# A change to a kernel

A Trainium2 kernel in raw Bass. Each change is traced through the code before it is run; then its result is given, and at the end why.

## The inputs

From the reference program:

~~~python
kernel_name = 'mk_metaformer_d1_conv_nchw128_r2_7d71d3'
_drawn_inputs = setup_inputs
def setup_inputs(seed: int=0):
    np.random.seed(seed)
    _w = jnp.asarray
    def _rec_inputs():
        import jax
        import jax.numpy as jnp
        _gk = jax.random.key(seed)
        x = 7.22e-05 + 1 * jax.random.normal(jax.random.fold_in(_gk, 1), (16, 64, 32, 32), jnp.float32)
        return x
    x = _rec_inputs()
    def _L0_conv_setup():
        import jax, jax.numpy as jnp
        import numpy as np
        from jax import lax
        def _conv2d_nchw(x, w, pad_h):
            return lax.conv_general_dilated(x, w, window_strides=(1, 1), padding=((pad_h, pad_h), (0, 0)), dimension_numbers=('NCHW', 'OIHW', 'NCHW'))
        key = jax.random.key(seed)
        ks = jax.random.split(key, 7)
        B, C, S, W = (16, 64, 32, 32)
        NH = 64
        return {'image': jax.random.normal(ks[0], (B, C, S, W), dtype=jnp.float32), 'w_itos': jax.random.normal(ks[1], (4 * NH, C, 3, 1), dtype=jnp.float32) * 0.05, 'b_itos': jax.random.normal(ks[2], (4 * NH,), dtype=jnp.float32) * 0.05, 'w_stos': jax.random.normal(ks[3], (4 * NH, NH, 3, 1), dtype=jnp.float32) * 0.05, 'b_stos': jax.random.normal(ks[4], (4 * NH,), dtype=jnp.float32) * 0.05, 'h0': jax.random.normal(ks[5], (NH, W, 1), dtype=jnp.float32), 'c0': jax.random.normal(ks[6], (NH, W, 1), dtype=jnp.float32)}
    _L0_conv_all = _L0_conv_setup()
    _L0_conv_in = {k: v for k, v in _L0_conv_all.items() if k in ('w_itos', 'b_itos', 'w_stos', 'b_stos', 'h0', 'c0')}
    del _L0_conv_all
    def _L0_ffn_setup():
        import jax, jax.numpy as jnp
        import numpy as np
        B, S, D, E, H, O, K = (256, 1024, 64, 32, 256, 64, 8)
        key = jax.random.key(seed)
        k0, k1, k2, k3 = jax.random.split(key, 4)
        x = jax.random.normal(k0, (B, S, D), dtype=jnp.float32)
        gate_w = jax.random.normal(k1, (E, D), dtype=jnp.float32) * (1.0 / np.sqrt(D))
        gate_b = jnp.zeros((E,), dtype=jnp.float32)
        weight1 = jax.random.uniform(k2, (E, D + 1, H), dtype=jnp.float32, minval=-1.0, maxval=1.0) * (1.0 / np.sqrt(D + 1))
        weight2 = jax.random.uniform(k3, (E, H + 1, O), dtype=jnp.float32, minval=-1.0, maxval=1.0) * (1.0 / np.sqrt(H + 1))
        return {'x': x, 'gate_w': gate_w, 'gate_b': gate_b, 'weight1': weight1, 'weight2': weight2}
    _L0_ffn_all = _L0_ffn_setup()
    _L0_ffn_in = {k: v for k, v in _L0_ffn_all.items() if k in ('gate_w', 'gate_b', 'weight1', 'weight2')}
    del _L0_ffn_all
    return {'x': x, 'L0_conv_w_itos': _L0_conv_in['w_itos'], 'L0_conv_b_itos': _L0_conv_in['b_itos'], 'L0_conv_w_stos': _L0_conv_in['w_stos'], 'L0_conv_b_stos': _L0_conv_in['b_stos'], 'L0_conv_h0': _L0_conv_in['h0'], 'L0_conv_c0': _L0_conv_in['c0'], 'L0_ffn_gate_w': _L0_ffn_in['gate_w'], 'L0_ffn_gate_b': _L0_ffn_in['gate_b'], 'L0_ffn_weight1': _L0_ffn_in['weight1'], 'L0_ffn_weight2': _L0_ffn_in['weight2']}
def setup_inputs(seed=0):
    import zlib
    import numpy as np
    out = dict(_drawn_inputs(seed))
    spreads = {'L0_ffn_gate_b': (0.0, 0.1)}
    factors = {'L0_conv_b_stos': 3.137,
     'L0_ffn_gate_w': 8.0,
     'L0_ffn_weight1': 8.0,
     'L0_ffn_weight2': 8.0}
    for name, (base, spread) in spreads.items():
        noise = np.random.default_rng([zlib.crc32(name.encode()), seed]).standard_normal(out[name].shape)
        drawn = base * np.exp(spread * noise) if base else spread * noise
        out[name] = jnp.asarray(drawn.astype(out[name].dtype))
    for name, factor in factors.items():
        out[name] = (out[name] * factor).astype(out[name].dtype)
    return out
~~~

## The kernel

This version passes the check below. Parts that the changes do not touch are left out, as marked.

~~~python
from contextlib import ExitStack
import concourse.bass as bass
from concourse import mybir
F32 = mybir.dt.float32
F16 = mybir.dt.float16
ACT = mybir.ActivationFunctionType
ALU = mybir.AluOpType
AX = mybir.AxisListType
B, C, S, W = 16, 64, 32, 32
E, K, H = 32, 8, 256
NB = B // 2
COLS = NB * W
RT = 4
TOK = RT * W
NT = S // RT
NG = NB // 2
QUAD = 4
GATES = 4 * C
GATE_ORDER = (3, 2, 0, 1)
PAD = W + 2
W_STACKS = ((1, 0, 0), (1, 1, 1), (1, 2, 2), (1, 0, 1), (0, 0, 0), (0, 1, 1), (0, 0, 1))
H_PARTS, H_PAIR, X_PARTS, X_PAIR = (0, 1, 2), 3, (4, 5), 6
H_STACKS, X_STACKS = range(4), range(4, 7)
EPS_CONV, EPS_FFN = 1e-6, 1e-5
YS = 4
DMA = 16
BN = 6
X_LOADS = ((0, 1), (1, 2), (2, 4), (4, 8))
AHEAD = 3
class Tile:
    def __init__(self, n, half, par):
        self.n, self.half, self.par = n, half, par
    def shift(self, d):
        p = self.par + d
        return Tile(self.n + d, self.half + p // 2, p % 2)
def known(v):
    return isinstance(v, int)
def wait(eng, sem, value):
    if not known(value) or value > 0:
        eng.wait_ge(sem, value)
def metaformer(nc, x, w_itos, b_itos, w_stos, b_stos, h0, c0, gate_w, gate_b, w1, w2, out, scratch0, scratch1):
    ctx = ExitStack()
    with ctx:
        def sb(name, shape, dt=F32):
            return ctx.enter_context(nc.sbuf_tensor(name, shape, dt))
        def sem(name):
            return ctx.enter_context(nc.semaphore(name))
# ... lines 48 to 87 left out
        xtok = sb("xtok", [128, NT, B, C])
        st1 = sb("st1", [128, B, BN])
        v1 = sb("v1", [128, 4, B])
        r1 = sb("r1", [128, B])
        r1t = sb("r1t", [B, TOK])
        rbf = sb("rbf", [128, NG, TOK])
        lgr = sb("lgr", [128, NG, TOK])
        lg = sb("lg", [128, NG, NT, TOK])
        top = sb("top", [128, NG, K])
        top_e = sb("top_e", [128, NG, K])
        gb_max = sb("gb_max", [128, NG])
        gb_sub = sb("gb_sub", [128, NG])
        esum = sb("esum", [128, NG])
        rsum = sb("rsum", [128, NG])
        pooled = sg_o[:, :].rearrange("p (g c) -> p g c", c=C)
# ... lines 103 to 106 left out
        unpicked = [tail_room[:, NT * TOK * g:NT * TOK * g + NT * TOK] for g in range(NG)]
# ... lines 108 to 116 left out
        psum = [ctx.enter_context(nc.psum_tensor(f"ps{i}", [128, 512], F32)) for i in range(8)]
        ps_of, ps_ig = psum[0:2], psum[2:4]
        ps_t = psum[4:6]
        ps_lg, ps_r = psum[6], psum[7]
        PICK_BANKS = psum[4:6] + psum[0:2]
        HID_BANKS = psum[0:2] + psum[4:6]
        HT_BANKS = psum[2:4] + psum[6:8]
        OT_BANKS = (psum[1], psum[4])
        OB_BANK = psum[5]
        Y_BANKS = psum[6:8] + psum[2:4] + psum[0:2] + psum[4:6]
# ... lines 127 to 180 left out
        s_ft = sem("s_ft")
        s_xtok = sem("s_xtok")
        s_bn1 = sem("s_bn1")
        s_fin1 = sem("s_fin1")
        s_r1 = sem("s_r1")
        s_xts = sem("s_xts")
        s_rb1 = sem("s_rb1")
        s_r1t = sem("s_r1t")
        s_r1c = sem("s_r1c")
        s_scr1 = sem("s_scr1")
        s_rbf = sem("s_rbf")
        s_lg = sem("s_lg")
        s_lgm = sem("s_lgm")
        s_lgm7 = sem("s_lgm7")
        s_top = sem("s_top")
        s_sub = sem("s_sub")
        s_exp = sem("s_exp")
        s_tope = sem("s_tope")
        s_unp = sem("s_unp")
        s_pick = [sem(f"s_pick{g}") for g in range(NG)]
        s_pt = sem("s_pt")
        s_ptm = sem("s_ptm")
        s_pool = sem("s_pool")
        s_pe = sem("s_pe")
# ... lines 205 to 221 left out
        NSTK = 4
        def half(h):
            return slice(C * h, C * h + C)
        def hi_rows(h):
            return slice(C * h, C * h + C)
        def lo_rows(h):
            return slice(C * (1 - h), C * (1 - h) + C)
        block = ctx.enter_context(nc.Block())
        @block.sync
        def _(q):
            def load_x_in(t):
                q.wait_ge(s_p0t, 2 * t.n)
                for h in range(2):
                    q.dma_start(x_in[half(h), :, :], x_cm[h, :, :, bass.ds(t.n * TOK, TOK)]).then_inc(s_xin, DMA)
            def store_r0(t):
                q.wait_ge(s_r0c, t.n)
                q.dma_start(scratch0[t.par], r0t[:, t.par, :]).then_inc(s_scr0, DMA)
            def spread_r0(t):
                q.wait_ge(s_scr0, DMA * t.n)
                for h in range(2):
                    q.dma_start(rb[half(h), :, :], scratch0[t.par].rearrange("(b h) t -> h b t", h=2)[h]
                                .partition_broadcast(C)).then_inc(s_rb, DMA)
            def stack_x(t):
                for h in (1, 0):
                    q.wait_ge(s_xhi[h], t.n + 1)
                    hi = x_parts[t.par][h][hi_rows(h), :, :]
                    pair = x_pair[t.par][h]
                    q.dma_start(pair[0:C, 1:RT, :], hi[:, 0:RT - 1, :]).then_inc(s_stk, DMA)
                    q.dma_start(pair[C:2 * C, :, :], hi).then_inc(s_stk, DMA)
                for h in range(2):
                    q.dma_start(x_pair[1 - t.par][h][0:C, 0:1, :], x_parts[t.par][h][hi_rows(h), RT - 1:RT, :]) \
                        .then_inc(s_below, DMA)
            def spread_r1(t):
                q.wait_ge(s_r1c, t.n + 1)
                q.dma_start(scratch1[:, :], r1t[:, :]).then_inc(s_scr1, DMA)
                q.wait_ge(s_scr1, DMA * (t.n + 1))
                r_g = scratch1.rearrange("(g q) t -> q g t", q=QUAD)
                for k in range(QUAD):
                    q.dma_start(rbf[E * k:E * k + E, :, :], r_g[k].partition_broadcast(E)).then_inc(s_rbf, DMA)
            def keep_x1(t):
                q.wait_ge(s_x1, RT * (t.n + 1))
                q.dma_start(xc[:, :, bass.ds(t.n, 1), :], x1t[:, t.par, :, :].unsqueeze(2)).then_inc(s_x1f, DMA)
            def phase(t, first=False, left=AHEAD):
                if not first and left >= AHEAD:
                    load_x_in(t.shift(AHEAD))
                if not first:
                    keep_x1(t.shift(-1))
                if left > 0:
                    stack_x(t.shift(1))
                if left > 1:
                    store_r0(t.shift(2))
                    spread_r0(t.shift(2))
                if not first:
                    spread_r1(t.shift(-1))
            t0, t7 = Tile(0, 0, 0), Tile(NT - 1, (NT - 1) // 2, 1)
            def load_x(k):
                a, b = X_LOADS[k]
                for h in range(2):
                    q.dma_start(xc[half(h), :, a:b, :], x_cm[h, :, :, a * TOK:b * TOK]
                                .rearrange("c b (n t) -> c b n t", t=TOK)).then_inc(s_x[k], DMA)
# ... lines 282 to 325 left out
        def _(p):
# ... lines 327 to 340 left out
            def rsqrt0(t):
                p.wait_ge(s_fin0, 5 * (t.n + 1))
                if known(t.n) and t.n == 2:
                    p.wait_ge(s_xs, 2)
                elif not known(t.n) or t.n > 2:
                    p.wait_ge(s_r0t, t.n - 2)
                p.tensor_tensor(r0[:, t.par, :], v0[:, t.par, 1, :], pow_exp[:, :], ALU.pow).then_inc(s_r0, 1)
            def rsqrt1(t):
                p.wait_ge(s_fin1, 5 * (t.n + 1))
                p.tensor_tensor(r1[:, :], v1[:, 1, :], pow_exp[:, :], ALU.pow).then_inc(s_r1, 1)
            def scale_tokens(t):
                p.wait_ge(s_r1, t.n + 1)
                here = xtok[:, bass.ds(t.n, 1), :, :].rearrange("p t b c -> p (t b) c")
                p.tensor_tensor(here, here, r1[:, :].unsqueeze(2).to_broadcast([128, B, C]), ALU.mult) \
                    .then_inc(s_xts, 1)
            def residual(t, i):
                n = RT * t.n + i
                p.wait_ge(s_h32, n + 1)
                rows = slice(W * i, W * i + W)
                p.tensor_tensor(x1t[:, t.par, :, rows].unsqueeze(2), xc[:, :, bass.ds(t.n, 1), rows],
                                h32[:, i % 2, :].rearrange("p (b w) -> p b w", w=W).unsqueeze(2), ALU.add) \
                    .then_inc(s_x1, 1)
            def scale_logits(t):
                p.wait_ge(s_lgr, t.n + 1)
                p.wait_ge(s_rbf, QUAD * DMA * (t.n + 1))
                p.tensor_tensor(lg[:, :, bass.ds(t.n, 1), :], lgr[:, :, :].unsqueeze(2), rbf[:, :, :].unsqueeze(2),
                                ALU.mult).then_inc(s_lgm, 1)
            def scale_rows(t, before):
                p.wait_ge(s_rb, 2 * DMA * t.n)
                for h in range(2):
                    p.wait_ge(s_xlo[h], t.n)
                p.tensor_tensor(xr[:, :, :, :],
                                xc[:, :, 1:, :][:, :, bass.ds(before, 1), :]
                                .rearrange("p b n (s w) -> p (n s) b w", w=W),
                                rb[:, :, :].rearrange("p b (s w) -> p s b w", w=W), ALU.mult).then_inc(s_xr, 1)
            def lo_of_x(t):
                p.wait_ge(s_xhi[0], t.n + 1)
                p.tensor_tensor(x_parts[t.par][0][lo_rows(0), :, :],
                                xr[half(0), :, :, :].rearrange("p s b w -> p s (b w)"),
                                x_parts[t.par][0][hi_rows(0), :, :], ALU.subtract).then_inc(s_xlo[0], 1)
            def phase(t, first=False, left=AHEAD):
                if not first:
                    residual(t, 0)
                if left > 0:
                    scale_rows(t.shift(1), t.n)
                if left > 1:
                    rsqrt0(t.shift(2))
                if first:
                    residual(t, 0)
                residual(t, 1)
                if not first:
                    rsqrt1(t.shift(-1))
                if left > 0:
                    if first:
                        p.wait_ge(s_x1, 2)
                    else:
                        p.wait_ge(s_r1, t.n)
                    lo_of_x(t.shift(1))
                    p.wait_ge(s_xlo[0], t.n + 2)
                residual(t, 2)
                if not first:
                    scale_tokens(t.shift(-1))
                residual(t, 3)
                if not first:
                    p.wait_ge(s_x1f, DMA * t.n)
                    scale_logits(t.shift(-1))
# ... lines 407 to 420 left out
                t = Tile(2 * k + 1, k, 1)
                phase(t)
                phase(t.shift(1))
            for left in (2, 1, 0):
                phase(t7.shift(-left), left=left)
            rsqrt1(t7)
            scale_tokens(t7)
            for g in range(NG - 1):
                p.wait_ge(s_unp, g + 1)
                tokens = lg[:, g, :, :].rearrange("p t k -> p (t k)")
                p.tensor_tensor(tokens, tokens, unpicked[g], ALU.subtract).then_inc(s_pick[g], 1)
        @block.scalar
        def _(a):
            def hi_of_x0():
                for h in (1, 0):
                    for k in range(2):
                        a.wait_ge(s_xst, k + 1)
                        ins = a.activation(x_parts[0][h][hi_rows(h), :, 4 * W * k:4 * W * k + 4 * W]
                                           .rearrange("p s (b w) -> p s b w", w=W),
                                           ps_t[k][half(h), :].rearrange("p (b s w) -> p s b w", s=RT, w=W), ACT.Copy)
                    ins.then_inc(s_xhi[h], 1)
            def hi_of_x(t):
                a.wait_ge(s_conv, RT * t.n - 3)
                for h in (1, 0):
                    a.wait_ge(s_xr, t.n)
                    a.activation(x_parts[t.par][h][hi_rows(h), :, :],
                                 xr[half(h), :, :, :].rearrange("p s b w -> p s (b w)"), ACT.Copy).then_inc(s_xhi[h], 1)
            def hi_part(n, slot, par):
                for h in range(2):
                    a.activation(h_stk[par][h][hi_rows(h), :, 1:W + 1],
                                 h32[half(h), slot, :].rearrange("p (b w) -> p b w", w=W), ACT.Copy) \
                        .then_inc(s_hhi, 1)
            def step(t, i, between=None):
                n, par = RT * t.n + i, i % 2
                a.wait_ge(s_gof, n + 1)
                wait(a, s_h32, n)
                a.activation(sg_o[:, :], ps_of[par][:, 0:COLS], ACT.Sigmoid, bias=bias[:, 3:4]).then_inc(s_so, 1)
                wait(a, s_cell, n)
                a.activation(sg_f[:, :], ps_of[par][:, COLS:2 * COLS], ACT.Sigmoid, bias=bias[:, 2:3]) \
                    .then_inc(s_sf, 1)
                a.wait_ge(s_h32, n + 1)
                hi_part(n, par, 1 - par)
                if between:
                    keep_tokens(between)
                a.wait_ge(s_gig, n + 1)
                a.activation(sg_i[:, :], ps_ig[par][:, 0:COLS], ACT.Sigmoid, bias=bias[:, 0:1]).then_inc(s_ig, 1)
                a.activation(th_g[:, :], ps_ig[par][:, COLS:2 * COLS], ACT.Tanh, bias=bias[:, 1:2]) \
                    .then_inc(s_ig, 1)
            def keep_tokens(t):
                for k in range(2):
                    a.wait_ge(s_ft, 2 * t.n + k + 1)
                    a.activation(xtok[:, bass.ds(t.n, 1), 8 * k:8 * k + 8, :].rearrange("p t b c -> p t (b c)"),
                                 ps_t[k][:, :].unsqueeze(1), ACT.Copy).then_inc(s_xtok, 1)
            def keep_r0t(t):
                a.wait_ge(s_r0t, t.n)
                if not known(t.n) or t.n > 2:
                    a.wait_ge(s_scr0, DMA * (t.n - 2))
                a.activation(r0t[:, t.par, :], ps_r[0:B, 0:TOK], ACT.Copy).then_inc(s_r0c, 1)
            def keep_r1t(t):
                a.wait_ge(s_r1t, t.n + 1)
                a.activation(r1t[:, :], ps_r[0:B, 0:TOK], ACT.Copy).then_inc(s_r1c, 1)
            def keep_logits(t):
                a.wait_ge(s_lg, t.n + 1)
                a.activation(lgr[:, :, :].rearrange("p g t -> p (g t)"), ps_lg[:, :], ACT.Copy).then_inc(s_lgr, 1)
            def phase(t, first=False, left=AHEAD):
                step(t, 0, between=None if first else t.shift(-1))
                if left > 0:
                    hi_of_x(t.shift(1))
                step(t, 1)
                if left > 1:
                    keep_r0t(t.shift(2))
                step(t, 2)
                if not first:
                    keep_r1t(t.shift(-1))
                    keep_logits(t.shift(-1))
                step(t, 3)
            t0, t7 = Tile(0, 0, 0), Tile(NT - 1, (NT - 1) // 2, 1)
            a.wait_ge(s_mask, QUAD * QUAD)
            a.activation(pmean[:, :], mask[:, :], ACT.Sigmoid).then_inc(s_warm, 1)
            a.wait_ge(s_wld, 4 * DMA)
            for n in H_STACKS:
                for d, tap in enumerate(W_STACKS[n][1:]):
                    a.activation(w_stack[:, :, n, C * d:C * d + C], w_rows[:, :, 1, tap:3 * C:3], ACT.Copy) \
                        .then_inc(s_whs, 1)
            def hi_of_weights(n):
                a.wait_ge(s_wt, min(n // 2 * 2 + 2, len(W_STACKS)))
                a.activation(w_hi[:, n, :], psum[n // 2][:, GATES * (n % 2):GATES * (n % 2) + GATES], ACT.Copy) \
                    .then_inc(s_whi, 1)
# ... lines 509 to 521 left out
            with a.Fori(0, (NT - 4) // 2) as k:
                t = Tile(2 * k + 1, k, 1)
                phase(t)
                phase(t.shift(1))
            for left in (2, 1, 0):
                phase(t7.shift(-left), left=left)
            keep_tokens(t7)
            a.wait_ge(s_lgm, NT - 1)
            keep_logits(t7)
            def exponentials(g):
                a.wait_ge(s_sub, 2 * g + 2)
                tokens = lg[:, g, :, :].rearrange("p t k -> p (t k)")
                a.activation(tokens, tokens, ACT.Exp, bias=gb_sub[:, g:g + 1], accum_out=esum[:, g:g + 1]) \
                    .then_inc(s_exp, 1)
                a.activation(top_e[:, g, :], top[:, g, :], ACT.Exp, bias=gb_sub[:, g:g + 1]).then_inc(s_exp, 1)
            def keep_picks(g):
                if g == 0:
                    a.wait_ge(s_x1f, DMA * NT)
                if g > 1:
                    a.wait_ge(s_pool, g - 1)
                for k in range(2):
                    a.wait_ge(s_pt, 2 * g + k + 1)
                    a.activation(pick_t[:, g % 2, 4 * k:4 * k + 4, :].rearrange("p t e -> p (t e)"),
                                 PICK_BANKS[2 * (g % 2) + k][:, :], ACT.Copy).then_inc(s_ptm, 1)
# ... lines 546 to 560 left out
            a.wait_ge(s_oi, 1)
            a.activation(o_img[:, :], psum[0][:, :], ACT.Copy).then_inc(s_oie, 1)
        @block.vector
        def _(v):
            def variances(t, st, var, s_bn, count, s_fin, eps):
                v.wait_ge(s_bn, count)
                v.tensor_tensor(var[:, 0, :], st[:, :, 1], st[:, :, 4], ALU.subtract).then_inc(s_fin, 1)
                v.tensor_scalar(var[:, 1, :], st[:, :, 2], 1.0 / C, eps, ALU.mult, ALU.add).then_inc(s_fin, 1)
                v.wait_ge(s_fin, 5 * t.n + 2)
                v.scalar_tensor_tensor(var[:, 2, :], var[:, 0, :], 0.25, var[:, 0, :], ALU.mult, ALU.mult) \
                    .then_inc(s_fin, 1)
                v.scalar_tensor_tensor(var[:, 3, :], st[:, :, 5], 1.0 / C, var[:, 1, :], ALU.mult, ALU.add) \
                    .then_inc(s_fin, 1)
                v.wait_ge(s_fin, 5 * t.n + 4)
                v.tensor_tensor(var[:, 1, :], var[:, 2, :], var[:, 3, :], ALU.add).then_inc(s_fin, 1)
            def stats0(t, banks, k):
                if k == 0 and (not known(t.n) or t.n > 1):
                    v.wait_ge(s_r0, t.n - 1)
                v.wait_ge(s_p0t, 2 * t.n + k + 1)
                for b in range(8):
                    ins = v.bn_stats(st0[:, t.par, 8 * k + b, :], banks[k][:, C * b:C * b + C])
                ins.then_inc(s_bn0, 1)
            def variances0(t):
                variances(t, st0[:, t.par, :, :], v0[:, t.par, :, :], s_bn0, 2 * t.n + 2, s_fin0, EPS_CONV)
            def scale_tokens0():
                v.wait_ge(s_r0, 1)
                for k in range(2):
                    v.tensor_tensor(xtok[:, 0, 8 * k:8 * k + 8, :], ps_t[k][:, :].rearrange("p (b c) -> p b c", c=C),
                                    r0[:, 0, 8 * k:8 * k + 8].unsqueeze(2).to_broadcast([128, 8, C]), ALU.mult) \
                        .then_inc(s_xs, 1)
            def lo_of_x0():
                for h in (1, 0):
                    v.wait_ge(s_xhi[h], 1)
                    for k in range(2):
                        cols = slice(4 * W * k, 4 * W * k + 4 * W)
                        ins = v.tensor_tensor(x_parts[0][h][lo_rows(h), :, cols].rearrange("p s (b w) -> p s b w", w=W),
                                              ps_t[k][half(h), :].rearrange("p (b s w) -> p s b w", s=RT, w=W),
                                              x_parts[0][h][hi_rows(h), :, cols]
                                              .rearrange("p s (b w) -> p s b w", w=W), ALU.subtract)
                    ins.then_inc(s_xlo[h], 1)
            def lo_of_x(t):
                v.wait_ge(s_xhi[1], t.n + 1)
                v.tensor_tensor(x_parts[t.par][1][lo_rows(1), :, :],
                                xr[half(1), :, :, :].rearrange("p s b w -> p s (b w)"),
                                x_parts[t.par][1][hi_rows(1), :, :], ALU.subtract).then_inc(s_xlo[1], 1)
            def lo_part(n, slot, par):
                for h in range(2):
                    v.wait_ge(s_hhi, 2 * (n + 1) + h + 1)
                    v.tensor_tensor(h_stk[par][h][lo_rows(h), :, 1:W + 1],
                                    h32[half(h), slot, :].rearrange("p (b w) -> p b w", w=W),
                                    h_stk[par][h][hi_rows(h), :, 1:W + 1], ALU.subtract).then_inc(s_hlo, 1)
                for h in range(2):
                    hi = h_stk[par][h][hi_rows(h), :, 1:W + 1]
                    v.tensor_copy(h_pair[par][h][0:C, :, 1:W + 1], hi).then_inc(s_hpair, 1)
                    v.tensor_copy(h_pair[par][h][C:2 * C, :, 0:W], hi).then_inc(s_hpair, 1)
            def step(t, i):
                n, par = RT * t.n + i, i % 2
                v.wait_ge(s_so, n + 1)
                wait(v, s_cell, n)
                if not (known(t.n) and n < 2):
                    v.wait_ge(s_x1, n - 1)
                v.tensor_tensor(h32[:, par, :], cell[:, par, :], sg_o[:, :], ALU.mult).then_inc(s_h32, 1)
                lo_part(n, par, 1 - par)
                v.wait_ge(s_sf, n + 1)
                v.tensor_tensor(fc[:, :], sg_f[:, :], cell[:, par, :], ALU.mult).then_inc(s_prod, 1)
                v.wait_ge(s_ig, 2 * n + 2)
                v.tensor_tensor(ig[:, :], sg_i[:, :], th_g[:, :], ALU.mult).then_inc(s_prod, 1)
                v.wait_ge(s_prod, 2 * n + 2)
                v.tensor_tensor(cell[:, 1 - par, :], fc[:, :], ig[:, :], ALU.add).then_inc(s_cell, 1)
            def stats1(t):
                v.wait_ge(s_xtok, 2 * t.n + 2)
                for b in range(B):
                    ins = v.bn_stats(st1[:, b, :], xtok[:, bass.ds(t.n, 1), b, :].rearrange("p t c -> p (t c)"))
                ins.then_inc(s_bn1, 1)
            def variances1(t):
                variances(t, st1, v1, s_bn1, t.n + 1, s_fin1, EPS_FFN)
            def phase(t, first=False, left=AHEAD):
                ahead = t.shift(AHEAD)
                for i in range(RT):
                    step(t, i)
                    if i == 0 and first:
                        center_gate()
                    if i == 2 and first:
                        keep_gate()
                    if i == 0 and not first:
                        stats1(t.shift(-1))
                    if i == 1 and not first:
                        variances1(t.shift(-1))
                    if i == 1 and left > 0:
                        lo_of_x(t.shift(1))
                    if i == 2 and left >= AHEAD:
                        stats0(ahead, ps_t, 0)
                    if i == 3 and left >= AHEAD:
                        stats0(ahead, ps_t, 1)
                        variances0(ahead)
# ... lines 656 to 668 left out
            v.wait_ge(s_wstep, 2)
            v.tensor_scalar(w_mean[:, :, :], w_mean[:, :, :], 1.0 / C, None, ALU.mult).then_inc(s_wstep, 1)
            v.wait_ge(s_wstep, 3)
            for n in X_STACKS:
# ... lines 673 to 676 left out
            def lo_of_weights(n):
                v.wait_ge(s_whi, min(n // 2 * 2 + 2, len(W_STACKS)))
                v.tensor_tensor(w_lo[:, n, :], psum[n // 2][:, GATES * (n % 2):GATES * (n % 2) + GATES],
                                w_hi[:, n, :], ALU.subtract).then_inc(s_wlo, 1)
            v.wait_ge(s_init, 4 * DMA)
            lo_part(-1, 1, 0)
# ... lines 683 to 690 left out
            def center_gate():
                v.wait_ge(s_wld2, (2 + QUAD + 1) * DMA)
                v.tensor_reduce(gw_mean[:, :], gw_rows[:, :], AX.X, ALU.add).then_inc(s_gws, 1)
                v.wait_ge(s_gws, 1)
                v.tensor_scalar(gw_mean[:, :], gw_mean[:, :], 1.0 / C, None, ALU.mult).then_inc(s_gws, 1)
                v.wait_ge(s_gws, 2)
                for h in range(2):
                    blk = gw_rows[E * h:E * h + E, C * h:C * h + C]
                    v.tensor_scalar(blk, blk, gw_mean[E * h:E * h + E, :], None, ALU.subtract).then_inc(s_gws, 1)
            def keep_gate():
                v.wait_ge(s_gwt, 1)
                v.tensor_copy(gw[:, :], ps_lg[:, 256:256 + 2 * E]).then_inc(s_gwc, 1)
                v.tensor_copy(b2[:, :], ps_lg[0:C, 384:384 + E]).then_inc(s_gwc, 1)
            phase(t0, first=True)
            with v.Fori(0, (NT - 4) // 2) as k:
                t = Tile(2 * k + 1, k, 1)
                phase(t)
                phase(t.shift(1))
            for left in (2, 1, 0):
                phase(t7.shift(-left), left=left)
            stats1(t7)
            variances1(t7)
            def tokens(g):
                return lg[:, g, :, :].rearrange("p t k -> p (t k)")
            def best(g):
                v.max(top[:, g, :], tokens(g)).then_inc(s_top, 1)
                v.wait_ge(s_top, g + 1)
                v.tensor_tensor(gb_max[:, g:g + 1], top[:, g, 0:1], gbias[:, :], ALU.add).then_inc(s_sub, 1)
                v.wait_ge(s_sub, 2 * g + 1)
                v.tensor_tensor(gb_sub[:, g:g + 1], gbias[:, :], gb_max[:, g:g + 1], ALU.subtract).then_inc(s_sub, 1)
            def pick(g):
                v.wait_ge(s_exp, 2 * g + 2)
                v.match_replace(unpicked[g], top_e[:, g, :], tokens(g), 0.0).then_inc(s_unp, 1)
                v.reciprocal(rsum[:, g:g + 1], esum[:, g:g + 1]).then_inc(s_rsum, 1)
            v.wait_ge(s_lgr, NT)
            v.wait_ge(s_rb1, 1)
            v.tensor_tensor(lg[:, :, NT - 1, :], lgr[:, :, :], psum[0][:, :].rearrange("p (g t) -> p g t", t=TOK),
                            ALU.mult).then_inc(s_lgm7, 1)
            v.wait_ge(s_lgm7, 1)
            v.wait_ge(s_lgm, NT - 1)
            best(0)
            best(1)
            pick(0)
            best(2)
            pick(1)
            best(3)
            pick(2)
            pick(3)
            v.wait_ge(s_unp, NG)
            v.tensor_tensor(tokens(NG - 1), tokens(NG - 1), unpicked[NG - 1], ALU.subtract).then_inc(s_pick[NG - 1], 1)
            v.wait_ge(s_pool, NG)
            v.wait_ge(s_rsum, NG)
            v.tensor_tensor(pooled[:, :, :], psum[2][:, 0:NG * C].rearrange("p (g c) -> p g c", c=C),
                            rsum[:, :].unsqueeze(2).to_broadcast([128, NG, C]), ALU.mult).then_inc(s_pe, 1)
            v.wait_ge(s_mask, QUAD * QUAD)
            v.tensor_tensor(rmask[:, :, :], rsum[:, :].unsqueeze(2).to_broadcast([128, NG, QUAD]),
                            mask[:, :].unsqueeze(1).to_broadcast([128, NG, QUAD]), ALU.mult).then_inc(s_rsum, 1)
            v.wait_ge(s_pe, 1)
            v.tensor_reduce(pmean[:, :], pooled[:, :, :], AX.X, ALU.add).then_inc(s_pe, 1)
            v.wait_ge(s_pe, 2)
            v.scalar_tensor_tensor(pooled[:, :, :], pmean[:, :].unsqueeze(2).to_broadcast([128, NG, C]), -1.0 / C,
                                   pooled[:, :, :], ALU.mult, ALU.add).then_inc(s_pe, 1)
            for k in range(4):
                v.wait_ge(s_ht, k + 1)
                v.tensor_copy(hid_t[:, 2 * k:2 * k + 2, :, :].rearrange("p q k j -> p (q k j)"), HT_BANKS[k][:, :]) \
                    .then_inc(s_hte, 1)
            for m in range(2):
                v.wait_ge(s_o, m + 1)
                v.tensor_tensor(o_t[:, :, B * m:B * m + B].rearrange("p i (q j) -> p i q j", j=QUAD),
                                OT_BANKS[m][0:C, :].rearrange("p (q j i) -> p i q j", q=4, j=QUAD)[:, 0:B, :, :],
                                b2[:, B * m:B * m + B].rearrange("p (q j) -> p q j", j=QUAD).unsqueeze(1)
                                .to_broadcast([C, B, 4, QUAD]), ALU.add).then_inc(s_oe, 1)
            v.wait_ge(s_ot, 1)
            v.wait_ge(s_rsum, NG + 1)
            for g in range(NG):
                v.tensor_tensor(o_blk[:, g, :, :], OB_BANK[:, C * g:C * g + C].unsqueeze(1).to_broadcast([128, QUAD, C]),
                                rmask[:, g, :].unsqueeze(2).to_broadcast([128, QUAD, C]), ALU.mult).then_inc(s_ob, 1)
            for n in range(2 * NB):
                b, k = n // 2, n % 2
# ... lines 770 to 772 left out
                v.tensor_tensor(y[:, b % YS, 512 * k:512 * k + 512], Y_BANKS[n % 8][:, :],
                                xc[:, b, 4 * k:4 * k + 4, :].rearrange("p t k -> p (t k)"), ALU.add).then_inc(s_ye, 1)
        @block.tensor
        def _(pe):
            def turn(out_, in_, rows):
                return pe.transpose(out_, in_, ident[0:rows, 0:rows])
            def conv_rows(t, i):
                n, par = RT * t.n + i, i % 2
                if i == 0:
                    pe.wait_ge(s_stk, DMA * NSTK * (t.n + 1))
                    if not known(t.n) or t.n > 0:
                        pe.wait_ge(s_below, 2 * DMA * t.n)
                    for h in range(2):
                        pe.wait_ge(s_xlo[h], t.n + 1)
                if not (known(t.n) and n < 2):
                    pe.wait_ge(s_ig, 2 * (n - 1))
                for gate in range(4):
                    bank = (ps_of, ps_ig)[gate // 2][par]
                    cols = slice(COLS * (gate % 2), COLS * (gate % 2) + COLS)
                    gate_w = slice(C * GATE_ORDER[gate], C * GATE_ORDER[gate] + C)
                    above = x_parts[1 - t.par if i == 0 else t.par]
                    for m, (w, stack, row) in enumerate(((w_hi[:, X_PARTS[0], gate_w], above, (i - 1) % RT),
                                                         (w_hi[:, X_PARTS[1], gate_w], x_parts[t.par], i),
                                                         (w_lo[:, X_PAIR, gate_w], x_pair[t.par], i))):
                        for h in range(2):
                            ins = pe.matmul(bank[half(h), cols], w, stack[h][:, row, :],
                                            start=gate % 2 == 0 and m == 0, stop=False)
                ins.then_inc(s_conv, 1)
            def conv_state(t, i, between=None):
                n, par = RT * t.n + i, i % 2
                pe.wait_ge(s_hlo, 2 * n + 2)
                for pair in range(2):
                    bank = (ps_of, ps_ig)[pair][par]
                    for m, (w, stack, tap) in enumerate([(w_hi, h_stk, 0), (w_hi, h_stk, 1), (w_hi, h_stk, 2),
                                                         (w_lo, h_stk, 2), (w_lo, h_pair, 0)]):
                        n_stack = H_PAIR if m == 4 else H_PARTS[tap]
                        if m == 4 and pair == 0:
                            pe.wait_ge(s_hpair, 4 * n + 4)
                        for gate in (2 * pair, 2 * pair + 1):
                            cols = slice(COLS * (gate % 2), COLS * (gate % 2) + COLS)
                            for h in range(2):
                                ins = pe.matmul(bank[half(h), cols], w[:, n_stack, C * GATE_ORDER[gate]:][:, 0:C],
                                                stack[par][h][:, :, tap:tap + W], start=False,
                                                stop=m == 4 and gate % 2 == 1)
                    ins.then_inc((s_gof, s_gig)[pair], 1)
                    if pair == 0 and between:
                        turn_x1(*between)
            def turn_in(banks, image):
                for k in range(2):
                    for b in range(4):
                        ins = turn(banks[k][:, 128 * b:128 * b + 128], image(4 * k + b), 128)
                    ins.then_inc(s_p0t, 1)
            def turn_r0(t):
                pe.wait_ge(s_r0, t.n + 1)
                turn(ps_r[0:B, 0:TOK], r0[:, t.par, :], 128).then_inc(s_r0t, 1)
            def turn_x1(t, stats):
                pe.wait_ge(s_x1, RT * (t.n + 1))
                for k in range(2):
                    if k == 1:
                        pe.wait_ge(s_bn0, stats)
                    for b in range(4):
                        ins = turn(ps_t[k][:, 128 * b:128 * b + 128], x1t[:, t.par, 4 * k + b, :], 128)
                    ins.then_inc(s_ft, 1)
            def logits(t):
                for g in range(NG):
                    for j in range(2):
                        ins = pe.matmul(ps_lg[C * j:C * j + C, TOK * g:TOK * g + TOK], gw[:, :],
                                        x1t[:, t.par, 2 * g + j, :], start=g == 0, stop=g == NG - 1)
                ins.then_inc(s_lg, 1)
            def turn_r1(t):
                pe.wait_ge(s_r1, t.n + 1)
                turn(ps_r[0:B, 0:TOK], r1[:, :], 128).then_inc(s_r1t, 1)
            def phase(t, first=False, left=AHEAD):
                for i in range(RT):
                    conv_state(t, i, between=None if first or i else (t.shift(-1), 2 * NT if left < 2 else 2 * t.n + 6))
                    if i == 2 and left >= AHEAD:
                        if first:
                            pe.wait_ge(s_bn0, 2 * AHEAD)
                            turn_in(ps_t, lambda b: xc[:, b, AHEAD, :])
                        else:
                            pe.wait_ge(s_xtok, 2 * t.n)
                            pe.wait_ge(s_xin, 2 * DMA * t.n)
                            turn_in(ps_t, lambda b: x_in[:, b, :])
                    if i == 1 and not first:
                        logits(t.shift(-1))
                    if i < RT - 1:
                        conv_rows(t, i + 1)
                    elif left > 0:
                        conv_rows(t.shift(1), 0)
                    if i == 1 and left > 1:
                        turn_r0(t.shift(2))
                    if i == 1 and first:
                        pe.wait_ge(s_gws, 4)
                        turn(ps_lg[:, 256:256 + 2 * E], gw_rows[:, :], 2 * E)
                        turn(ps_lg[0:C, 384:384 + E], b2_rows[:, :], E).then_inc(s_gwt, 1)
                    if i == 3 and first:
                        pe.wait_ge(s_gwc, 2)
                    if i == 2 and not first:
                        if left > 1:
                            pe.wait_ge(s_r0c, t.n + 2)
                        turn_r1(t.shift(-1))
# ... lines 874 to 879 left out
            def turn_weights(n):
                for m in range(2):
                    ins = turn(psum[n // 2][:, GATES * (n % 2) + 128 * m:][:, 0:128], w_stack[:, m, n, :], 128)
                ins.then_inc(s_wt, 1)
# ... lines 884 to 920 left out
            def turn_picks(g):
                pe.wait_ge(s_pick[g], 1)
                wait(pe, s_ptm, 2 * (g - 1))
                for k in range(2):
                    for m in range(4):
                        ins = turn(PICK_BANKS[2 * (g % 2) + k][:, 128 * m:128 * m + 128], lg[:, g, 4 * k + m, :], 128)
                    ins.then_inc(s_pt, 1)
            def pool(g):
                pe.wait_ge(s_ptm, 2 * g + 2)
                pe.wait_ge(s_xts, NT)
                for m in range(NT):
                    for k in range(QUAD):
                        ins = pe.matmul(psum[2][E * k:E * k + E, C * g:C * g + C], pick_t[:, g % 2, m, E * k:E * k + E],
                                        xtok[:, m, QUAD * g + k, :], start=g + m == 0,
                                        stop=g == NG - 1 and m == NT - 1)
                ins.then_inc(s_pool, 1)
# ... lines 937 to 989 left out
_INS = ["x", "L0_conv_w_itos", "L0_conv_b_itos", "L0_conv_w_stos", "L0_conv_b_stos", "L0_conv_h0", "L0_conv_c0",
        "L0_ffn_gate_w", "L0_ffn_gate_b", "L0_ffn_weight1", "L0_ffn_weight2"]
def kernel(**inputs):
# ... lines 993 to 997 left out
    for name in _INS:
        a = np.ascontiguousarray(inputs[name])
        arrays[f"in_{name}"] = a
        args.append(nc.dram_tensor(f"in_{name}", a.shape, F32, kind="ExternalInput").ap())
    args.append(nc.dram_tensor("out", (B, C, S, W), F32, kind="ExternalOutput").ap())
    args.append(nc.dram_tensor("scratch0", (2, B, TOK), F32, kind="Internal").ap())
    args.append(nc.dram_tensor("scratch1", (B, TOK), F32, kind="Internal").ap())
# ... lines 1005 to 1008 left out
~~~

## The check

Each version is built for the chip and then run in the instruction-level simulator with its race detector on. The run must end, and the outputs must be finite and agree with the reference within bounds. A version can fail by a data race, a semaphore race, a deadlock, NaN or inf, wrong values, a read of memory that it has not written, or a refusal by the build. The simulator fills memory that was never written with NaN and refuses most reads of bytes that still belong to an earlier tile.

## Change 1, to the kernel above

~~~diff
--- before.py
+++ after.py
@@ -22,6 +22,7 @@
 H_PARTS, H_PAIR, X_PARTS, X_PAIR = (0, 1, 2), 3, (4, 5), 6
 H_STACKS, X_STACKS = range(4), range(4, 7)
 EPS_CONV, EPS_FFN = 1e-6, 1e-5
+EARLY = 6
 YS = 4
 DMA = 16
 BN = 6
@@ -93,6 +94,7 @@
         rbf = sb("rbf", [128, NG, TOK])
         lgr = sb("lgr", [128, NG, TOK])
         lg = sb("lg", [128, NG, NT, TOK])
+        cands = sb("cands", [128, NG, 2 * K])
         top = sb("top", [128, NG, K])
         top_e = sb("top_e", [128, NG, K])
         gb_max = sb("gb_max", [128, NG])
@@ -192,6 +194,7 @@
         s_lg = sem("s_lg")
         s_lgm = sem("s_lgm")
         s_lgm7 = sem("s_lgm7")
+        s_early = sem("s_early")
         s_top = sem("s_top")
         s_sub = sem("s_sub")
         s_exp = sem("s_exp")
@@ -425,7 +428,7 @@
                 phase(t7.shift(-left), left=left)
             rsqrt1(t7)
             scale_tokens(t7)
-            for g in range(NG - 1):
+            for g in range(1, NG):
                 p.wait_ge(s_unp, g + 1)
                 tokens = lg[:, g, :, :].rearrange("p t k -> p (t k)")
                 p.tensor_tensor(tokens, tokens, unpicked[g], ALU.subtract).then_inc(s_pick[g], 1)
@@ -450,11 +453,13 @@
                     a.activation(h_stk[par][h][hi_rows(h), :, 1:W + 1],
                                  h32[half(h), slot, :].rearrange("p (b w) -> p b w", w=W), ACT.Copy) \
                         .then_inc(s_hhi, 1)
-            def step(t, i, between=None):
+            def step(t, i, between=None, final=False):
                 n, par = RT * t.n + i, i % 2
                 a.wait_ge(s_gof, n + 1)
                 wait(a, s_h32, n)
                 a.activation(sg_o[:, :], ps_of[par][:, 0:COLS], ACT.Sigmoid, bias=bias[:, 3:4]).then_inc(s_so, 1)
+                if final:
+                    return
                 wait(a, s_cell, n)
                 a.activation(sg_f[:, :], ps_of[par][:, COLS:2 * COLS], ACT.Sigmoid, bias=bias[:, 2:3]) \
                     .then_inc(s_sf, 1)
@@ -493,7 +498,7 @@
                 if not first:
                     keep_r1t(t.shift(-1))
                     keep_logits(t.shift(-1))
-                step(t, 3)
+                step(t, 3, final=left == 0)
             t0, t7 = Tile(0, 0, 0), Tile(NT - 1, (NT - 1) // 2, 1)
             a.wait_ge(s_mask, QUAD * QUAD)
             a.activation(pmean[:, :], mask[:, :], ACT.Sigmoid).then_inc(s_warm, 1)
@@ -525,6 +530,7 @@
                 phase(t.shift(1))
             for left in (2, 1, 0):
                 phase(t7.shift(-left), left=left)
+            a.wait_ge(s_bn1, NT + 1)
             keep_tokens(t7)
             a.wait_ge(s_lgm, NT - 1)
             keep_logits(t7)
@@ -613,13 +619,15 @@
                     hi = h_stk[par][h][hi_rows(h), :, 1:W + 1]
                     v.tensor_copy(h_pair[par][h][0:C, :, 1:W + 1], hi).then_inc(s_hpair, 1)
                     v.tensor_copy(h_pair[par][h][C:2 * C, :, 0:W], hi).then_inc(s_hpair, 1)
-            def step(t, i):
+            def step(t, i, final=False):
                 n, par = RT * t.n + i, i % 2
                 v.wait_ge(s_so, n + 1)
                 wait(v, s_cell, n)
                 if not (known(t.n) and n < 2):
                     v.wait_ge(s_x1, n - 1)
                 v.tensor_tensor(h32[:, par, :], cell[:, par, :], sg_o[:, :], ALU.mult).then_inc(s_h32, 1)
+                if final:
+                    return
                 lo_part(n, par, 1 - par)
                 v.wait_ge(s_sf, n + 1)
                 v.tensor_tensor(fc[:, :], sg_f[:, :], cell[:, par, :], ALU.mult).then_inc(s_prod, 1)
@@ -627,6 +635,9 @@
                 v.tensor_tensor(ig[:, :], sg_i[:, :], th_g[:, :], ALU.mult).then_inc(s_prod, 1)
                 v.wait_ge(s_prod, 2 * n + 2)
                 v.tensor_tensor(cell[:, 1 - par, :], fc[:, :], ig[:, :], ALU.add).then_inc(s_cell, 1)
+            def best_early(g):
+                v.wait_ge(s_lgm, EARLY)
+                v.max(cands[:, g, 0:K], lg[:, g, 0:EARLY, :].rearrange("p t k -> p (t k)")).then_inc(s_early, 1)
             def stats1(t):
                 v.wait_ge(s_xtok, 2 * t.n + 2)
                 for b in range(B):
@@ -637,7 +648,10 @@
             def phase(t, first=False, left=AHEAD):
                 ahead = t.shift(AHEAD)
                 for i in range(RT):
-                    step(t, i)
+                    step(t, i, final=left == 0 and i == RT - 1)
+                    if left == 0 and i > 0:
+                        for g in ((0,), (1,), (2, 3))[i - 1]:
+                            best_early(g)
                     if i == 0 and first:
                         center_gate()
                     if i == 2 and first:
@@ -708,13 +722,19 @@
                 phase(t.shift(1))
             for left in (2, 1, 0):
                 phase(t7.shift(-left), left=left)
-            stats1(t7)
-            variances1(t7)
+            for k in range(2):
+                v.wait_ge(s_ft, 2 * NT - 1 + k)
+                for b in range(8):
+                    ins = v.bn_stats(st1[:, 8 * k + b, :], ps_t[k][:, C * b:C * b + C])
+                ins.then_inc(s_bn1, 1)
+            variances(t7, st1, v1, s_bn1, NT + 1, s_fin1, EPS_FFN)
             def tokens(g):
                 return lg[:, g, :, :].rearrange("p t k -> p (t k)")
             def best(g):
-                v.max(top[:, g, :], tokens(g)).then_inc(s_top, 1)
-                v.wait_ge(s_top, g + 1)
+                v.max(cands[:, g, K:2 * K], lg[:, g, EARLY:NT, :].rearrange("p t k -> p (t k)")).then_inc(s_top, 1)
+                v.wait_ge(s_top, 2 * g + 1)
+                v.max(top[:, g, :], cands[:, g, :]).then_inc(s_top, 1)
+                v.wait_ge(s_top, 2 * g + 2)
                 v.tensor_tensor(gb_max[:, g:g + 1], top[:, g, 0:1], gbias[:, :], ALU.add).then_inc(s_sub, 1)
                 v.wait_ge(s_sub, 2 * g + 1)
                 v.tensor_tensor(gb_sub[:, g:g + 1], gbias[:, :], gb_max[:, g:g + 1], ALU.subtract).then_inc(s_sub, 1)
@@ -728,23 +748,24 @@
                             ALU.mult).then_inc(s_lgm7, 1)
             v.wait_ge(s_lgm7, 1)
             v.wait_ge(s_lgm, NT - 1)
+            v.wait_ge(s_early, NG)
             best(0)
             best(1)
             pick(0)
+            v.wait_ge(s_unp, 1)
+            v.tensor_tensor(tokens(0), tokens(0), unpicked[0], ALU.subtract).then_inc(s_pick[0], 1)
             best(2)
             pick(1)
             best(3)
             pick(2)
             pick(3)
-            v.wait_ge(s_unp, NG)
-            v.tensor_tensor(tokens(NG - 1), tokens(NG - 1), unpicked[NG - 1], ALU.subtract).then_inc(s_pick[NG - 1], 1)
-            v.wait_ge(s_pool, NG)
             v.wait_ge(s_rsum, NG)
-            v.tensor_tensor(pooled[:, :, :], psum[2][:, 0:NG * C].rearrange("p (g c) -> p g c", c=C),
-                            rsum[:, :].unsqueeze(2).to_broadcast([128, NG, C]), ALU.mult).then_inc(s_pe, 1)
             v.wait_ge(s_mask, QUAD * QUAD)
             v.tensor_tensor(rmask[:, :, :], rsum[:, :].unsqueeze(2).to_broadcast([128, NG, QUAD]),
                             mask[:, :].unsqueeze(1).to_broadcast([128, NG, QUAD]), ALU.mult).then_inc(s_rsum, 1)
+            v.wait_ge(s_pool, NG)
+            v.tensor_tensor(pooled[:, :, :], psum[2][:, 0:NG * C].rearrange("p (g c) -> p g c", c=C),
+                            rsum[:, :].unsqueeze(2).to_broadcast([128, NG, C]), ALU.mult).then_inc(s_pe, 1)
             v.wait_ge(s_pe, 1)
             v.tensor_reduce(pmean[:, :], pooled[:, :, :], AX.X, ALU.add).then_inc(s_pe, 1)
             v.wait_ge(s_pe, 2)
@@ -776,7 +797,7 @@
         def _(pe):
             def turn(out_, in_, rows):
                 return pe.transpose(out_, in_, ident[0:rows, 0:rows])
-            def conv_rows(t, i):
+            def conv_rows(t, i, gates=4):
                 n, par = RT * t.n + i, i % 2
                 if i == 0:
                     pe.wait_ge(s_stk, DMA * NSTK * (t.n + 1))
@@ -786,7 +807,7 @@
                         pe.wait_ge(s_xlo[h], t.n + 1)
                 if not (known(t.n) and n < 2):
                     pe.wait_ge(s_ig, 2 * (n - 1))
-                for gate in range(4):
+                for gate in range(gates):
                     bank = (ps_of, ps_ig)[gate // 2][par]
                     cols = slice(COLS * (gate % 2), COLS * (gate % 2) + COLS)
                     gate_w = slice(C * GATE_ORDER[gate], C * GATE_ORDER[gate] + C)
@@ -798,22 +819,23 @@
                             ins = pe.matmul(bank[half(h), cols], w, stack[h][:, row, :],
                                             start=gate % 2 == 0 and m == 0, stop=False)
                 ins.then_inc(s_conv, 1)
-            def conv_state(t, i, between=None):
+            def conv_state(t, i, between=None, gates=4):
                 n, par = RT * t.n + i, i % 2
                 pe.wait_ge(s_hlo, 2 * n + 2)
-                for pair in range(2):
+                for pair in range((gates + 1) // 2):
                     bank = (ps_of, ps_ig)[pair][par]
                     for m, (w, stack, tap) in enumerate([(w_hi, h_stk, 0), (w_hi, h_stk, 1), (w_hi, h_stk, 2),
                                                          (w_lo, h_stk, 2), (w_lo, h_pair, 0)]):
                         n_stack = H_PAIR if m == 4 else H_PARTS[tap]
                         if m == 4 and pair == 0:
                             pe.wait_ge(s_hpair, 4 * n + 4)
-                        for gate in (2 * pair, 2 * pair + 1):
+                        last_gate = min(2 * pair + 1, gates - 1)
+                        for gate in range(2 * pair, last_gate + 1):
                             cols = slice(COLS * (gate % 2), COLS * (gate % 2) + COLS)
                             for h in range(2):
                                 ins = pe.matmul(bank[half(h), cols], w[:, n_stack, C * GATE_ORDER[gate]:][:, 0:C],
                                                 stack[par][h][:, :, tap:tap + W], start=False,
-                                                stop=m == 4 and gate % 2 == 1)
+                                                stop=m == 4 and gate == last_gate)
                     ins.then_inc((s_gof, s_gig)[pair], 1)
                     if pair == 0 and between:
                         turn_x1(*between)
@@ -844,7 +866,8 @@
                 turn(ps_r[0:B, 0:TOK], r1[:, :], 128).then_inc(s_r1t, 1)
             def phase(t, first=False, left=AHEAD):
                 for i in range(RT):
-                    conv_state(t, i, between=None if first or i else (t.shift(-1), 2 * NT if left < 2 else 2 * t.n + 6))
+                    conv_state(t, i, between=None if first or i else (t.shift(-1), 2 * NT if left < 2 else 2 * t.n + 6),
+                               gates=1 if left == 0 and i == RT - 1 else 4)
                     if i == 2 and left >= AHEAD:
                         if first:
                             pe.wait_ge(s_bn0, 2 * AHEAD)
@@ -856,7 +879,7 @@
                     if i == 1 and not first:
                         logits(t.shift(-1))
                     if i < RT - 1:
-                        conv_rows(t, i + 1)
+                        conv_rows(t, i + 1, gates=1 if left == 0 and i == RT - 2 else 4)
                     elif left > 0:
                         conv_rows(t.shift(1), 0)
                     if i == 1 and left > 1:
~~~

### Trace

1. The diff, hunk by hunk.
- `EARLY = 6`; new SBUF tile `cands` [128, 4, 16] fp32, 256 bytes per partition; new semaphore `s_early`.
- Pool tail: the subtract loop runs over g = 1..3 instead of 0..2.
- Scalar `step` gets `final`, which returns after the `sg_o` sigmoid; it is used for step 3 of tile 7.
- Scalar tail: `a.wait_ge(s_bn1, NT + 1)` is put before `keep_tokens(t7)`.
- Vector `step` gets `final`, which returns after `h32`. `best_early` writes `cands[:, g, 0:K]` from tiles 0..5 of `lg`.
- Vector tail: `stats1(t7)` becomes `bn_stats` straight from `ps_t[k]` (banks 4 and 5) behind `s_ft`. `best` becomes two maxima. The group 0 subtract moves here; `rmask` moves ahead of `pooled`.
- PE: `gates=1` for the last `conv_rows` and `conv_state`.

2. Truncated last step, n = 31, par = 1. Could a consumer wait for a count that no longer comes? `conv_rows(t7, 3, gates=1)` waits `s_ig >= 60`; step 29 brings `s_ig` to 60. It writes gate 0 into `psum[1][:, 0:256]`, with `start` at m = 0. `conv_state` waits `s_hlo >= 64` and `s_hpair >= 128`. The initial `lo_part(-1)` plus steps 0..30 give 32 calls of 2 and 4, so 64 and 128. With gates = 1, `range((gates + 1) // 2)` is one pass, `last_gate` is 0, and `stop` falls on gate 0 at m = 4; `s_gof` reaches 32. Scalar waits `s_gof >= 32`, then vector `s_so >= 32` and `s_cell >= 31`, and writes `h32`. Residual 31 waits `s_h32 >= 32`. These counts close. Waits in the left-out lines on `s_gig`, `s_hhi` or `s_cell` cannot be checked.

3. `best_early`. For g = 0 it runs after vector step (t7, 1) and waits `s_lgm >= 6`. Pool's phase for tile 6 ends with `scale_logits(t5)`, the sixth increment, so columns 0..5 are written. Could Pool be writing what is read? The next write is tile 6, `bass.ds(6, 1)`, which is outside `0:EARLY`. Does a cycle form? Pool's tile 6 phase needs only tile 6 `h32` values and the scalar work of that phase, all ahead of this point. No cycle shows.

4. `best(g)`. `s_early >= 4` covers `cands[:, g, 0:8]`; tile 6 is covered by `s_lgm >= 7` and tile 7 by `s_lgm7 >= 1`. The late maximum writes `cands[:, g, 8:16]` and raises `s_top` to 2g + 1, which is waited for; the merge raises it to 2g + 2, also waited for. Order is best 0, 1, 2, 3, so the totals match. `s_sub` still gains two per group. The eight largest of both halves' eight largest are the eight largest overall. This is closed by `v.wait_ge(s_top, 2 * g + 2)`.

5. Group 0 subtract on vector: `pick(0)` gives `s_unp = 1`, which is waited for, and `s_exp >= 2` precedes it for the exponentials in place. Each `s_pick[g]` has one incrementer. Pool's loop waits `s_unp` 2, 3, 4 for groups 1, 2, 3. The moved `rmask` waits `s_rsum >= NG` and `s_mask` itself. Nothing opens here.

6. Direct statistics for tile 7. Vector waits `s_ft >= 15`, then 16; `turn_x1` raises `s_ft` once per bank, so bank 4 is complete at 15 and bank 5 at 16. PE writes bank 5 while vector reads bank 4, two different banks. `stats1` raised `s_bn1` seven times for tiles 0..6; two more give 9 = NT + 1, the count passed to `variances`. Scalar's `s_bn1 >= 9` keeps its PSUM reads behind vector's, so no bank collision arises between those two engines.

7. What wait went with the removed `stats1(t7)`? It held `v.wait_ge(s_xtok, 2 * t.n + 2)`, that is `s_xtok >= 16`. It was the link from scalar's writes of `xtok[:, 7]` to later users. Who uses that slice next? Pool: `rsqrt1(t7)` waits `s_fin1 >= 40`, then `scale_tokens(t7)` waits only `p.wait_ge(s_r1, t.n + 1)`, that is 8, and reads and rewrites `xtok[:, 7]` in place.

8. The new chain to that access is `s_ft` 16, vector `bn_stats`, `s_bn1` 9, five variance operations, `s_fin1` 40, Pool pow, `s_r1` 8, Pool multiply. The chain to the writes is `s_bn1` 9, then two scalar copies `PSUM -> xtok[:, 7:8, 0:8]` and `[8:16]`, each raising `s_xtok`. Both branch from `s_bn1 >= 9` and never join before the multiply. Could another Pool wait supply the join? The printed tail is `rsqrt1(t7)` directly followed by `scale_tokens(t7)`. Earlier Pool waits concern `s_x1f`, `s_lgr` and `s_rbf` of tile 6 at most, and scalar issues `keep_logits(t7)` only after `keep_tokens(t7)`. Before the change, `s_bn1` for tile 7 followed `s_xtok >= 16`, so `s_r1` carried the order; now it does not. The left-out Pool lines stand before this tail, and a wait there for tile 7's `s_xtok` would block Pool from the residuals on which tile 7's transposes depend.

9. Does timing hide it? The Trainium skill's overview page says engines run in parallel and are ordered only through semaphores. By the ScalarE cost in the skill's VectorE page, a PSUM-to-SBUF copy of 512 elements takes about (172 + 512)/1.2 = 570 ns, so the two take about 1.1 us. The competing branch is five vector operations on [128, 16] and one small Pool pow, of comparable length. Pool's multiply may therefore start while scalar is still writing. If Pool reads first, it meets `xtok[:, 7]` not yet written, or scalar overwrites scaled tokens with raw ones. The pair is unordered on every schedule.

10. Remaining place: `turn_picks(0)` writes banks 4 and 5, which scalar reads in `keep_tokens(t7)`. `s_pick[0]` follows `s_exp`, which scalar issues after those copies, so that access closes. `pool` waits `s_xts >= NT`, which covers Pool's multiply but not scalar's copy order.

11. Weighing: the counts of the truncated step and the merged maxima close in the printed lines. The fault is the lost `s_xtok` link between scalar's `keep_tokens(t7)` and Pool's `scale_tokens(t7)` on `xtok[:, 7]`. Reading unwritten NaN or getting wrong values would be schedule-dependent consequences of it, while the missing order itself is certain. The forecast is a data race report on `xtok`.

Verdict before the run: it fails with a data race (chance of passing: 4 in 100).

### Result

The version failed with a data race.

~~~text
RaceCondition: Single-core race (core 0)
READ(xtok) without proper synchronization with prior op WRITE(xtok) which is Activation instruction #260, but this READ is only synchronized with Activation instructions through #259.
Prior Instruction I-1083 : ACT Activation wait:S[s_ft]>=15 out=[dt.float32@xtok_set+7168:[[8192, 128], [1, 512]]] in=[dt.float32@ps4_set:[[512, 128], [1, 512]], 0, 1, 0] func=ActivationFunctionType.Copy  update:S[s_xtok]++1
Current Instruction I-617 :  PL TensorTensor wait:S[s_r1]>=8 out=[dt.float32@xtok_set+7168:[[8192, 128], [1, 1024]]] in=[dt.float32@xtok_set+7168:[[8192, 128], [1, 1024]], dt.float32@r1_set:[[16, 128], [1, 16], [0, 64]]] op=AluOpType.mult  update:S[s_xts]++1
~~~

## Trying a fix

Steps 7 and 8 found this. ACT I-1083, #260, writes `xtok[:, 7, 0:8]` at offset 7168; Pool I-617 reads all of `xtok[:, 7]`, synchronized only through #259. `s_r1` no longer carries `s_xtok`, so Pool must wait for both copies itself.

~~~diff
--- before.py
+++ after.py
@@ -428,4 +428,5 @@
                 phase(t7.shift(-left), left=left)
             rsqrt1(t7)
+            p.wait_ge(s_xtok, 2 * NT)
             scale_tokens(t7)
             for g in range(1, NG):
~~~

`s_xtok` gains two per tile, so 16 counts both copies of tile 7 and puts them before the multiply. `keep_tokens(t7)` needs `s_ft` and `s_bn1`, neither of which depends on Pool's multiply, so no cycle forms. No space is added. The remaining risk is a second fault behind this one, likely in left-out tail lines or in `tail_room`, whose storage is not printed; the printed counts close. Chance of passing: 85 in 100.

The patched version passed the check.

The run confirms that 16 counts of `s_xtok` close the race; the patched version was not run on a chip. The patch cures the fault and adds no more order than the multiply needs, since it touches both halves of the tile. Scalar's copies may still overlap the variances and Pool's pow, and all of change 1 stays. The forecast's worry about `tail_room` did not show in the check. The TensorE call that turns tile 7 stands in left-out lines, so that no cycle forms through it rests on this run.

## Why change 1 failed

The deciding rule is in the Trainium skill's overview: engines run in parallel and only semaphores order them. Before the change, `stats1(t7)` waited `s_xtok` >= 16 ahead of its `bn_stats`, and that wait let `s_bn1`, `s_fin1` and `s_r1` carry scalar's finished copies to Pool.

A chip is exposed too. Pool could read old bytes, or scalar could write unscaled tokens over scaled ones. Which side would come first is not run.

The trace in hindsight. The trace's forecast was right. Step 7 decided it, by asking which wait left with `stats1(t7)`, and step 8 showed that the branches never meet before the multiply.

One sentence of step 3 is too narrow: Pool's tile 6 phase needs more than tile 6 `h32` values and scalar's work, since its printed waits also name `s_fin1` and `s_xlo[1]` from vector and `s_rb`, `s_x1f` and `s_rbf` from the sync engine's DMAs. Those are issued in the tile 6 phases or before, so its conclusion of no cycle stands.

Step 8's list of earlier Pool waits is too short as well: tile 7's residuals wait for `s_h32` up to 32. Those counts come before tile 7's transposes and so before scalar's copies, so they cannot supply the order and the conclusion stands. Step 8 argued about left-out Pool lines, and the result settles that none supplied the order. Step 9's timing is an estimate, not run. Step 2 left waits in unprinted lines open; the patched version keeps the truncated last step and ends correctly in the simulator, as it does with the early maxima of steps 3 and 4.

To carry over. When a consumer is moved from a copied buffer to the copy's source, list every later access to the copied buffer and check that each is still ordered after the copy, by a wait of its own or through a chain of waits.
